# A change to a kernel

A Trainium2 kernel in raw Bass. Each change is traced through the code before it is run; then its result is given, and at the end why.

## The inputs

From the reference program:

~~~python
kernel_name = 'mk_flamingo_gated_d1_seqx_r4_d4fdd2'
~~~

The reference program's inputs, by name, type and shape:

~~~text
x: float32 [1, 2048, 256]
ctx_1024: float32 [1, 1601, 256]
g_xattn: float32 [1]
g_ffn: float32 [1]
L0_ffn_gate_w: float32 [256, 8]
L0_ffn_gate_b: float32 [8]
L0_ffn_expert_w: float32 [8, 256, 512]
L0_ffn_expert_b: float32 [8, 512]
L0_ffn_out_w: float32 [512, 256]
L0_ffn_out_b: float32 [256]
~~~

## The kernel

This version passes the check below. Parts that the changes do not touch are left out, as marked.

~~~python
from contextlib import ExitStack
import concourse.bass as bass
from concourse import mybir
ALU = mybir.AluOpType
ACT = mybir.ActivationFunctionType
F32 = mybir.dt.float32
F16 = mybir.dt.float16
I32 = mybir.dt.int32
AX_X = mybir.AxisListType.X
P = 128
BANK = 512
LN2 = 0.6931471805599453
PROB_SHIFT = 10 * LN2
CTX_SCALE = 2.0 ** 16
C_UNSCALE = 2.0 ** -16
W_SCALE = 2.0 ** 8
M_SCALE = 2.0 ** -8
OUT_UNSCALE = 2.0 ** -8
EPS = 1e-5
def bass_flamingo_gated_block(
    nc: bass.Bass,
    x: bass.AP,
    ctx_rows: bass.AP,
    ctx_cols: bass.AP,
    g_xattn: bass.AP,
    g_ffn: bass.AP,
    gate_w: bass.AP,
    gate_b: bass.AP,
    expert_wt: bass.AP,
    expert_bt: bass.AP,
    out_w: bass.AP,
    out_b: bass.AP,
    out: bass.AP,
):
    _, T, D = x.shape
    S = ctx_rows.shape[1]
    NE, H, _ = expert_wt.shape
    O = out_w.shape[1]
    NT = T // P
    NS = -(-S // P)
    NF = S // P
    REST = S - NF * P
    KD = D // P
    KH = H // P
    NC = T // BANK
    WS = 2
    NU = NE * KD
    WU = 4
    XG = 4
    NX = NT // XG
    POOL_T = T - BANK
    NSL = NT + NE - 1
    ROW = D + 3
    R_RS, R_NMR, R_ID = D, D + 1, D + 2
    ID_BITS = 3
    GROUP = 8
    NG_SLOT = -(-NSL // GROUP)
    NOBODY = 1 << 20
    REGION = P + T
    EMPTY0 = NE * REGION
    assert KD == 2 and NC == 4 and NS == NF + 1 and NF % 2 == 0 and D == O == 256 and NE == 1 << ID_BITS
    def below(i, n):
        return isinstance(i, int) and i < n
    with ExitStack() as stack:
        def sb(name, shape, dt):
            return stack.enter_context(nc.sbuf_tensor(name, shape, dt))
        def sem(name):
            return stack.enter_context(nc.semaphore(name))
        xr = sb("xr", [P, NT, ROW], F32)
        xt = xr[:, :, 0:D]
        xr_id = xr[:, :, :].bitcast(I32)[:, :, R_ID]
        ctx = sb("ctx", [P, NS, D], F32)
        prob = sb("prob", [P, 2, T], F32)
        ynorm = prob[:, :, :].rearrange("p b (t d) -> p (b t) d", d=D)
        wT = prob[:, :, :].rearrange("p b t -> p (b t)").bitcast(F16)[:, 0:WU * 2 * KH * P].rearrange(
            "p (u s c d) -> p u s c d", u=WU, s=2, c=KH)
        yT_hi = sb("yT_hi", [P, KD, T], F16)
        yT_lo = sb("yT_lo", [P, KD, T], F16)
        fold_hi, fold_lo = yT_hi, yT_lo
        cT_hi = sb("cT_hi", [P, NS, D], F16)
        cT_lo = sb("cT_lo", [P, NS, D], F16)
        ctxn_hi, ctxn_lo = cT_hi, cT_lo
        p_hi = sb("p_hi", [P, NS, T], F16)
        p_lo = sb("p_lo", [P, NS, T], F16)
        ow = p_lo[:, NF, :].bitcast(F32).rearrange("p (c o) -> p c o", c=KH)
        wT_late = [p[:, NF - KH:NF, :] for p in (p_hi, p_lo)]
        srt = p_lo[:, :, :].rearrange("p j t -> p (j t)")[:, 0:NSL * ROW * 2].bitcast(F32).rearrange("p (s w) -> p s w", w=ROW)
        srt_id = p_lo[:, :, :].rearrange("p j t -> p (j t)")[:, 0:NSL * ROW * 2].bitcast(I32).rearrange("p (s w) -> p s w", w=ROW)
        bias2 = p_hi[0:2, 0, 0:NE * O]
        assert NSL * ROW * 2 <= (NF - KH) * T and NU - WU <= NT and NU == NT
        stage = sb("stage", [P, KD * S], F32)
        ctxT = stage[:, :].rearrange("p (k s) -> p k s", k=KD)
        ew = stage[:, 0:WS * KH * D].rearrange("p (w c d) -> p w c d", w=WS, c=KH)
        late = ctx[:, :, :].rearrange("p j d -> p (j d)")
        y2 = late[:, 0:4 * D].rearrange("p (b d) -> p b d", b=4)
        y2T = late[:, 4 * D:8 * D].bitcast(F16).rearrange("p (b s k t) -> p b s k t", b=4, s=2, k=KD)
        bias_f = late[0:NE, 8 * D:9 * D]
        bias_hl = late[0:NE, 9 * D:10 * D].bitcast(F16).rearrange("e (s o) -> e s o", s=2)
        rest = 10 * D
        full = late[:, rest:rest + NE * NT].rearrange("p (e n) -> p e n", e=NE)
        before = late[:, rest + NE * NT:rest + NE * (NT + NE)].rearrange("p (e f) -> p e f", e=NE)
        rest += NE * (NT + NE)
        ended, begun, where = [late[:, rest + n * NSL * NE:rest + (n + 1) * NSL * NE].rearrange("p (s e) -> p s e", e=NE)
                               for n in range(3)]
        empty = sb("empty", [P, ROW], F32)
        empty_id = empty[:, :].bitcast(I32)[:, R_ID:R_ID + 1]
        ow_hi = sb("ow_hi", [P, KH, O], F16)
        ow_lo = sb("ow_lo", [P, KH, O], F16)
        eb = sb("eb", [P, KH, NE], F32)
        eb_hi = sb("eb_hi", [P, KH, NE], F16)
        eb_lo = sb("eb_lo", [P, KH, NE], F16)
        ob = sb("ob", [NE, O], F32)
        gw = sb("gw", [P, KD, NE], F32)
        gw_hi = sb("gw_hi", [P, KD, NE], F16)
        gw_lo = sb("gw_lo", [P, KD, NE], F16)
        gb = sb("gb", [P, NE], F32)
        gates = sb("gates", [P, 2], F32)
        tgates = sb("tgates", [P, 2], F32)
        gscale = sb("gscale", [P, 3], F32)
        ctxn = sb("ctxn", [P, D], F32)
        ident = sb("ident", [P, P], F32)
        ones16 = sb("ones16", [P, P], F16)
        lower16 = sb("lower16", [P, P], F16)
        desc = sb("desc", [P, NE], F32)
        count_i = sb("count_i", [P, NSL], I32)
        first_i = sb("first_i", [P, NE], I32)
        where_i = sb("where_i", [P, NSL, NE], I32)
        first = sb("first", [P, NE], F32)
        where0 = sb("where0", [P, NSL, NE], F32)
        id_unit = sb("id_unit", [P, NG_SLOT, GROUP], F32)
        slots = sb("slots", [P, NSL], F32)
        thr = sb("thr", [P, NT], F32)
        earlier = sb("earlier", [P, NE, NE], F32)
        eps = sb("eps", [P, 1], F32)
        spare = sb("spare", [P, 2], F32)
        held = sb("held", [P, 1], F32)
        stat6 = sb("stat6", [P, NT, 6], F32)
        stat2 = sb("stat2", [P, NT, 2], F32)
        sd = sb("sd", [P, NT], F32)
        rs = sb("rs", [P, NT], F32)
        newt = sb("newt", [P, NT], F32)
        nmr = sb("nmr", [P, NT], F32)
        cmax = sb("cmax", [P, NC], F32)
        smax = sb("smax", [P, NS], F32)
        nbias = sb("nbias", [P, NS], F32)
        zsum = sb("zsum", [P, NS], F32)
        rz = sb("rz", [P, NS], F32)
        bstat6 = sb("bstat6", [P, 2, 6], F32)
        bstat2 = sb("bstat2", [P, 2, 2], F32)
        bsd = sb("bsd", [P, 2], F32)
# ... lines 151 to 153 left out
        wmax = sb("wmax", [P, 1], F32)
        onehot = sb("onehot", [P, NT, NE], F16)
        seen = sb("seen", [P, NT + 1, NE], F16)
        placing = sb("placing", [P, NE], F32)
        place = sb("place", [P, NT], I32)
# ... lines 159 to 163 left out
        slot_ids = sb("slot_ids", [P, NG_SLOT], I32)
        end_row = sb("end_row", [P, NE], F32)
        slot_row = sb("slot_row", [P, NSL], I32)
        ps = stack.enter_context(nc.psum_tensor("ps", [P, 8, BANK], F32))
        C_BANKS, FOLD_BANKS, T_BANKS, G_BANK, R_BANK, BIAS_BANK = (7, 5), (2, 3, 4), (6, 0), 1, 0, 4
        logits_ps = ps[:, G_BANK, 0:NE]
        rank_ps = ps[:, R_BANK, 0:NE]
        count_ps = ps[:, G_BANK, NE:2 * NE]
        sorted_rows = nc.dram_tensor("sorted_rows", [NE * REGION + P, ROW], F32, kind="Internal").ap()
        def sems(text):
            return [sem(name) for name in text.split()]
        x_first = sem("x_first")
        x_loaded = [sem(f"x_loaded{g}") for g in range(NX)]
        ctxT_loaded = [sem(f"ctxT_loaded{g}") for g in range(3)]
        ew_loaded = [sem(f"ew_loaded{w}") for w in range(WS)]
        slot_loaded = [sem(f"slot_loaded{s}") for s in range(NSL)]
        ctx_loaded, small_loaded, ow_loaded, bias_loaded, bias_spread = sems(
            "ctx_loaded small_loaded ow_loaded bias_loaded bias_spread")
        emptied, sorted_out, padded, out_stored = sems("emptied sorted_out padded out_stored")
        ident_zeroed, eps_ready, ident_ready, consts_ready, empty_ready, iota_done = sems(
            "ident_zeroed eps_ready ident_ready consts_ready empty_ready iota_done")
        stat6_done, stat2_done, sd_ready, rs_done, nmr_done, y_act, y_dve, y_pool = sems(
            "stat6_done stat2_done sd_ready rs_done nmr_done y_act y_dve y_pool")
        tr_ready, tr_hi_done, tr_lo_done, cT_hi_done, cT_ready = sems(
            "tr_ready tr_hi_done tr_lo_done cT_hi_done cT_ready")
        tanh_done, gscale_ready, w_scaled, w_hi_done, w_ready = sems("tanh_done gscale_ready w_scaled w_hi_done w_ready")
        chunk_ready, cmax_done = sems("chunk_ready cmax_done")
        scores_ready, smax_done, nbias_ready, exp_done, p_hi_ready, p_lo_ready, p_lo_pool_ready = sems(
            "scores_ready smax_done nbias_ready exp_done p_hi_ready p_lo_ready p_lo_pool_ready")
        rz_ready, ctxn_done, ctxn_hi_done, ctxn_ready = sems("rz_ready ctxn_done ctxn_hi_done ctxn_ready")
        bias_acc, bias_step = sems("bias_acc bias_step")
        wT_scaled, wT_hi_done, wT_lo_done, fold_ready, fold_hi_done, fold_lo_done = sems(
            "wT_scaled wT_hi_done wT_lo_done fold_ready fold_hi_done fold_lo_done")
        c_ready, x1_done, b6_done, b2_done, bsd_ready, brs_done, bnmr_ready = sems(
            "c_ready x1_done b6_done b2_done bsd_ready brs_done bnmr_ready")
        y2_ready, y2T_ready, y2T_hi_done, y2T_lo_done = sems("y2_ready y2T_ready y2T_hi_done y2T_lo_done")
        logits_ready, lg_done, lmax_done, wsel_done, wmax_done, onehot_ready, seen_ready = sems(
            "logits_ready lg_done lmax_done wsel_done wmax_done onehot_ready seen_ready")
        rank_ready, place_added, place_masked, place_ready = sems("rank_ready place_added place_masked place_ready")
        counts_ready, route_step, slot_ids_ready, slot_row_ready = sems(
            "counts_ready route_step slot_ids_ready slot_row_ready")
        z_act, z_dve, zT_ready, zT_hi_done, zT_lo_done, o_ready, o_done = sems(
            "z_act z_dve zT_ready zT_hi_done zT_lo_done o_ready o_done")
        x_view = x.rearrange("a (p i) d -> p (a i) d", i=NT)
        out_rows = out.rearrange("a t d -> (a t) d")
        ctx_full = ctx_rows[:, 0:NF * P, :].rearrange("a (j p) d -> p (a j) d", p=P)
        ctx_rest = ctx_rows[0, NF * P:S, :]
        ctxT_view = ctx_cols.rearrange("(k p) s -> p k s", p=P)
        CT_CUTS = (0, 2 * P, 8 * P, S)
        def group_io(n):
            src = ps[:, 6 + n % 2, :].rearrange("p (k c) -> p k c", k=KD)
            return src, [t[:, :, 2 * n * P:2 * (n + 1) * P] for t in (yT_hi, yT_lo)]
        NG = NT // 2
        def weights(n, part):
            return wT[:, n, part, :, :] if below(n, WU) else wT_late[part][:, :, bass.ds((n - WU) * P, P)]
        block = stack.enter_context(nc.Block())
        @block.sync
        def _(sp):
            sp.dma_start(xt[:, 0:2, :], x_view[:, 0:2, :]).then_inc(x_first, 16)
            sp.dma_start(xt[:, 2:XG, :], x_view[:, 2:XG, :]).then_inc(x_loaded[0], 16)
            for g in range(1, NX):
                sp.dma_start(xt[:, XG * g:XG * (g + 1), :], x_view[:, XG * g:XG * (g + 1), :]).then_inc(x_loaded[g], 16)
            for g in range(1, 3):
                a, b = CT_CUTS[g:g + 2]
                sp.dma_start(ctxT[:, :, a:b], ctxT_view[:, :, a:b]).then_inc(ctxT_loaded[g], 16)
            sp.dma_start(gates[:, 0:1], g_xattn.rearrange("(a b) -> a b", a=1).broadcast_to([P, 1])).then_inc(small_loaded, 16)
            sp.dma_start(gates[:, 1:2], g_ffn.rearrange("(a b) -> a b", a=1).broadcast_to([P, 1])).then_inc(small_loaded, 16)
            sp.dma_start(gw[:, :, :], gate_w.rearrange("(k p) e -> p k e", p=P)).then_inc(small_loaded, 16)
            sp.dma_start(gb[:, :], gate_b.rearrange("(a e) -> a e", a=1).broadcast_to([P, NE])).then_inc(small_loaded, 16)
            sp.dma_start(eb[:, :, :], expert_bt.rearrange("(c p) e -> p c e", p=P)).then_inc(small_loaded, 16)
            sp.dma_start(ow, out_w.rearrange("(c p) o -> p c o", p=P)).then_inc(ow_loaded, 16)
            sp.dma_start(ctx[:, 0:NF, :], ctx_full).then_inc(ctx_loaded, 16)
            sp.dma_start(ctx[0:REST, NF, :], ctx_rest).then_inc(ctx_loaded, 16)
            sp.dma_start(ob[:, :], out_b.rearrange("(a o) -> a o", a=1).broadcast_to([NE, O])).then_inc(bias_loaded, 16)
            sp.wait_ge(cT_ready, NS)
            for e in range(NE):
                if e >= WS:
                    sp.wait_ge(wT_lo_done, KD * (e - WS + 1))
                sp.dma_start(ew[:, e % WS, :, :], expert_wt[e].rearrange("(c p) d -> p c d", p=P)).then_inc(ew_loaded[e % WS], 16)
            sp.wait_ge(empty_ready, 2)
            for e in range(NE + 1):
                sp.dma_start(sorted_rows[e * REGION:e * REGION + P, :], empty[:, :]).then_inc(padded, 16)
            sp.wait_ge(bias_step, 4)
            sp.wait_ge(c_ready, NT)
            for h in range(2):
                sp.dma_start(bias2[h:h + 1, :].rearrange("a (e o) -> a e o", e=NE),
                             bias_hl[:, h, :]).then_inc(bias_spread, 16)
            sp.wait_ge(slot_row_ready, 1)
            sp.wait_ge(sorted_out, 16 * NT)
            sp.wait_ge(padded, 16 * (NE + 1))
            for s in range(NSL):
                row = nc.sync.value_load(slot_row[0:1, s:s + 1], min_val=0, max_val=EMPTY0)
                sp.dma_start(srt[:, s, :], sorted_rows[bass.ds(row, P), :]).then_inc(slot_loaded[s], 16)
            sp.wait_ge(out_stored, 16 * NSL)
        @block.gpsimd
        def _(pool):
            nc.gpsimd.memset(eps[:, :], EPS).then_inc(eps_ready, 1)
            nc.gpsimd.memset(ident[:, :], 0.0).then_inc(ident_zeroed, 1)
            pool.wait_ge(ident_zeroed, 1)
            nc.gpsimd.affine_select(out=ident[:, :], in_=ident[:, :], compare_op=ALU.not_equal, fill=1.0,
                                    base=0, pattern=[[-1, P]], channel_multiplier=1).then_inc(ident_ready, 1)
            def split_columns(j, r):
                hi, lo = [t[:, j, :].rearrange("p (k c) -> p k c", k=KD)[:, :, 0:r] for t in (cT_hi, cT_lo)]
                src = ctxT[:, :, j * P:j * P + r]
                nc.gpsimd.tensor_copy(hi, src).then_inc(cT_hi_done, 1)
                pool.wait_ge(cT_hi_done, j + 1)
                nc.gpsimd.tensor_tensor(lo, src, hi, ALU.subtract).then_inc(cT_ready, 1)
            def norm_tiles(g):
                pool.wait_ge(nmr_done, g + 1)
                for i in range(XG * g + 2, XG * (g + 1)):
                    nc.gpsimd.tensor_scalar(ynorm[:, i, :], xt[:, i, :], rs[:, i:i + 1], nmr[:, i:i + 1],
                                            ALU.mult, ALU.add).then_inc(y_pool, 1)
            pool.wait_ge(ctxT_loaded[0], 16)
# ... lines 277 to 288 left out
            def normalise_context(j, b, r):
                hi = ctxn_hi[0:r, bass.ds(j, 1), :].rearrange("p a d -> p (a d)")
                lo = ctxn_lo[0:r, bass.ds(j, 1), :].rearrange("p a d -> p (a d)")
                pool.wait_ge(ctxn_done, j + 1)
                nc.gpsimd.tensor_copy(hi, ctxn[0:r, :]).then_inc(ctxn_hi_done, 1)
                pool.wait_ge(ctxn_hi_done, j + 1)
                nc.gpsimd.tensor_tensor(lo, ctxn[0:r, :], hi, ALU.subtract).then_inc(ctxn_ready, 1)
                pool.wait_ge(p_hi_ready, j + 1)
                nc.gpsimd.tensor_tensor(p_lo[0:r, bass.ds(j, 1), POOL_T:T].rearrange("p a t -> p (a t)"), prob[0:r, b, POOL_T:T],
                                        p_hi[0:r, bass.ds(j, 1), POOL_T:T].rearrange("p a t -> p (a t)"),
                                        ALU.subtract).then_inc(p_lo_pool_ready, 1)
            def constants():
# ... lines 301 to 325 left out
            def split_weight(n, whole, hi, lo):
                nc.gpsimd.tensor_scalar(whole, whole, W_SCALE, None, ALU.mult).then_inc(w_scaled, 1)
                pool.wait_ge(w_scaled, n + 1)
                nc.gpsimd.tensor_copy(hi, whole).then_inc(w_hi_done, 1)
                pool.wait_ge(w_hi_done, n + 1)
                nc.gpsimd.tensor_tensor(lo, whole, hi, ALU.subtract).then_inc(w_ready, 1)
            def split_out_w(c):
                split_weight(c, ow[:, c, :], ow_hi[:, c, :], ow_lo[:, c, :])
# ... lines 334 to 343 left out
            pool.wait_ge(small_loaded, 80)
            split_weight(KH, eb[:, :, :], eb_hi[:, :, :], eb_lo[:, :, :])
            split_weight(KH + 1, gw[:, :, :], gw_hi[:, :, :], gw_lo[:, :, :])
            nc.gpsimd.tensor_scalar(gb[:, :], gb[:, :], W_SCALE, None, ALU.mult).then_inc(w_ready, 1)
            normalise_context(5, 1, P)
            split_columns(10, P)
            normalise_context(6, 0, P)
            split_columns(11, P)
            normalise_context(7, 1, P)
            split_columns(NF, REST)
            with pool.Fori(4, NF // 2) as h:
                normalise_context(2 * h, 0, P)
                normalise_context(2 * h + 1, 1, P)
            normalise_context(NF, 0, REST)
            constants()
            def weight_low(n):
                unit = ew[:, n // KD % WS, :, n % KD * P:(n % KD + 1) * P]
                pool.wait_ge(wT_hi_done, n + 1)
                nc.gpsimd.tensor_scalar(unit, unit, W_SCALE, None, ALU.mult).then_inc(wT_scaled, 1)
                pool.wait_ge(wT_scaled, n + 1)
                nc.gpsimd.tensor_tensor(weights(n, 1), unit, weights(n, 0), ALU.subtract).then_inc(wT_lo_done, 1)
            def scatter(i):
                pool.wait_ge(place_ready, i + 1)
                pool.wait_ge(bnmr_ready, i + 1)
                nc.gpsimd.indirect_dma_start(sorted_rows, bass.IndirectOffsetOnAxis(ap=place[:, i:i + 1], axis=0),
                                             xr[:, i, :], None).then_inc(sorted_out, 16)
# ... lines 370 to 380 left out
        def _(act):
# ... lines 382 to 384 left out
            def root(g):
                act.wait_ge(stat2_done, XG * (g + 1))
                nc.scalar.activation(sd[:, XG * g:XG * (g + 1)], stat2[:, XG * g:XG * (g + 1), 1], ACT.Sqrt,
                                     bias=eps[:, 0:1]).then_inc(sd_ready, 1)
            def norm_tiles(g):
                act.wait_ge(nmr_done, g + 1)
                for i in range(XG * g, XG * g + 2):
                    nc.scalar.activation(ynorm[:, i, :], xt[:, i, :], ACT.Identity, bias=nmr[:, i:i + 1],
                                         scale=rs[:, i:i + 1]).then_inc(y_act, 1)
            def group_high(n):
                src, (hi, _) = group_io(n)
                act.wait_ge(tr_ready, n + 1)
                nc.scalar.activation(hi, src, ACT.Copy).then_inc(tr_hi_done, 1)
# ... lines 398 to 409 left out
            def softmax(j, b, r):
                act.wait_ge(nbias_ready, j + 1)
                if not below(j, 2):
                    act.wait_ge(p_lo_ready, j - 1)
                    act.wait_ge(p_lo_pool_ready, j - 1)
                nc.scalar.activation(prob[0:r, b, :], ps[0:r, 4 * b:4 * b + 4, :].rearrange("p a c -> p (a c)"), ACT.Exp,
                                     bias=nbias[0:r, bass.ds(j, 1)], accum_out=zsum[0:r, bass.ds(j, 1)]).then_inc(exp_done, 1)
                act.wait_ge(exp_done, j + 1)
                nc.scalar.activation(p_hi[0:r, bass.ds(j, 1), :].rearrange("p a t -> p (a t)"), prob[0:r, b, :],
                                     ACT.Copy).then_inc(p_hi_ready, 1)
            softmax(0, 0, P)
            softmax(1, 1, P)
            with act.Fori(1, NF // 2) as h:
                softmax(2 * h, 0, P)
                softmax(2 * h + 1, 1, P)
            act.wait_ge(w_ready, KH)
            softmax(NF, 0, REST)
            nc.scalar.activation(spare[:, 1:2], eps[:, 0:1], ACT.Sqrt)
            def weight_high(n, slot, k, uses):
                act.wait_ge(ew_loaded[slot], 16 * uses)
                if not below(n, WU):
                    act.wait_ge(c_ready, n - WU + 1)
                nc.scalar.activation(weights(n, 0), ew[:, slot, :, k * P:(k + 1) * P], ACT.Copy,
                                     scale=W_SCALE).then_inc(wT_hi_done, 1)
            def fold_hi_copy(n):
                e, k = n // KD, n % KD
                act.wait_ge(fold_ready, n + 1)
                nc.scalar.activation(fold_hi[:, k, e * O:(e + 1) * O], ps[:, FOLD_BANKS[n % 3], 0:O], ACT.Copy,
                                     scale=gscale[:, 1:2]).then_inc(fold_hi_done, 1)
            def y2T_out(i, b):
                act.wait_ge(y2T_ready, i + 1)
                if not below(i, 2):
                    act.wait_ge(logits_ready, i - 1)
                nc.scalar.activation(y2T[:, b, 0, :, :], ps[:, T_BANKS[0], 0:D].rearrange("p (k t) -> p k t", k=KD),
                                     ACT.Copy).then_inc(y2T_hi_done, 1)
            def norm2(i, b):
                act.wait_ge(b2_done, i + 1)
                nc.scalar.activation(bsd[:, b:b + 1], bstat2[:, b, 1:2], ACT.Sqrt, bias=eps[:, 0:1]).then_inc(bsd_ready, 1)
                act.wait_ge(bnmr_ready, i + 1)
                if not below(i, 2):
                    act.wait_ge(y2T_ready, i - 1)
                row = xr[:, bass.ds(i, 1), :].rearrange("p a d -> p (a d)")
                nc.scalar.activation(y2[:, b, :], row[:, 0:D], ACT.Identity, bias=row[:, R_NMR:R_NMR + 1],
                                     scale=row[:, R_RS:R_RS + 1]).then_inc(y2_ready, 1)
            def slot_norm(s):
                act.wait_ge(slot_loaded[s], 16)
                if s >= 4:
                    act.wait_ge(zT_ready, s - 3)
                nc.scalar.activation(y2[:, s % 4, :], srt[:, s, 0:D], ACT.Identity, bias=srt[:, s, R_NMR:R_NMR + 1],
                                     scale=srt[:, s, R_RS:R_RS + 1]).then_inc(z_act, 1)
            def slot_hi(s):
                act.wait_ge(zT_ready, s + 1)
                if s >= 4:
                    act.wait_ge(o_ready, s - 3)
                nc.scalar.activation(y2T[:, s % 4, 0, :, :], ps[:, T_BANKS[s % 2], 0:D].rearrange("p (k t) -> p k t", k=KD),
                                     ACT.Copy).then_inc(zT_hi_done, 1)
            act.wait_ge(ctxn_done, NS)
            act.wait_ge(p_lo_ready, NS)
            act.wait_ge(p_lo_pool_ready, NS)
            def step(s, u):
                y2T_out(s - 1, 1 - u)
                norm2(s, u)
# ... lines 472 to 496 left out
            for s in range(2, NSL):
                slot_hi(s)
                if s % 2 == 0 and s + 4 < NSL:
                    slot_norm(s + 4)
        @block.vector
        def _(dve):
            def aggregate(g):
                dve.wait_ge(stat6_done, XG * (g + 1))
                for i in range(XG * g, XG * (g + 1)):
                    nc.vector.bn_aggr(stat2[:, i, :], stat6[:, i, :]).then_inc(stat2_done, 1)
# ... lines 507 to 509 left out
                def statistic(h):
                    if g + 1 < NX:
                        i = XG * (g + 1) + h
                        nc.vector.bn_stats(stat6[:, i, :], xt[:, i, :]).then_inc(stat6_done, 1)
# ... lines 514 to 535 left out
            def group_low(n):
                src, (hi, lo) = group_io(n)
                dve.wait_ge(tr_hi_done, n + 1)
                nc.vector.tensor_tensor(lo, src, hi, ALU.subtract).then_inc(tr_lo_done, 1)
# ... lines 540 to 550 left out
            def chunk_max(c):
                dve.wait_ge(chunk_ready, c + 1)
                nc.vector.tensor_reduce(cmax[:, c:c + 1], ps[:, c, :], AX_X, ALU.max).then_inc(cmax_done, 1)
            chunk_max(0)
            chunk_max(1)
# ... lines 556 to 566 left out
            def row_max(j, b, r):
                dve.wait_ge(scores_ready, j)
                c = bass.ds(j, 1)
                nc.vector.tensor_reduce(smax[0:r, c], ps[0:r, 4 * b:4 * b + 4, :].rearrange("p a c -> p (a c)"), AX_X,
                                        ALU.max).then_inc(smax_done, 1)
                dve.wait_ge(smax_done, j + 1)
                nc.vector.tensor_scalar(nbias[0:r, c], smax[0:r, c], -1.0, PROB_SHIFT, ALU.mult, ALU.add).then_inc(nbias_ready, 1)
            def split_prob(j, b, r):
                c = bass.ds(j, 1)
                dve.wait_ge(exp_done, j + 1)
                nc.vector.reciprocal(rz[0:r, c], zsum[0:r, c]).then_inc(rz_ready, 1)
                dve.wait_ge(rz_ready, j + 1)
                if not below(j, 1):
                    dve.wait_ge(ctxn_ready, j)
                nc.vector.tensor_scalar(ctxn[0:r, :], ctx[0:r, c, :].rearrange("p a d -> p (a d)"), rz[0:r, c],
                                        gscale[0:r, 0:1], ALU.mult, ALU.mult).then_inc(ctxn_done, 1)
                dve.wait_ge(p_hi_ready, j + 1)
                nc.vector.tensor_tensor(p_lo[0:r, c, 0:POOL_T].rearrange("p a t -> p (a t)"), prob[0:r, b, 0:POOL_T],
                                        p_hi[0:r, c, 0:POOL_T].rearrange("p a t -> p (a t)"), ALU.subtract).then_inc(p_lo_ready, 1)
            row_max(1, 1, P)
            dve.wait_ge(ctx_loaded, 32)
# ... lines 588 to 597 left out
            def fold_lo_part(n):
                e, k = n // KD, n % KD
                dve.wait_ge(fold_hi_done, n + 1)
                w = slice(e * O, (e + 1) * O)
                nc.vector.scalar_tensor_tensor(out=fold_lo[:, k, w], in0=ps[:, FOLD_BANKS[n % 3], 0:O], scalar=gscale[:, 1:2],
                                               in1=fold_hi[:, k, w], op0=ALU.mult, op1=ALU.subtract).then_inc(fold_lo_done, 1)
            def folded_bias():
                dve.wait_ge(ctxn_done, NS)
                dve.wait_ge(bias_acc, 1)
                dve.wait_ge(bias_loaded, 16)
                nc.vector.scalar_tensor_tensor(out=bias_f, in0=ps[0:NE, BIAS_BANK, 0:O], scalar=C_UNSCALE, in1=ob[:, :],
                                               op0=ALU.mult, op1=ALU.add).then_inc(bias_step, 1)
                dve.wait_ge(bias_step, 1)
                nc.vector.tensor_scalar(bias_f, bias_f, gscale[0:NE, 2:3], None, ALU.mult).then_inc(bias_step, 1)
                dve.wait_ge(bias_step, 2)
                nc.vector.tensor_copy(bias_hl[:, 0, :], bias_f).then_inc(bias_step, 1)
                dve.wait_ge(bias_step, 3)
                nc.vector.tensor_tensor(bias_hl[:, 1, :], bias_f, bias_hl[:, 0, :], ALU.subtract).then_inc(bias_step, 1)
            def choose(i):
                last = not below(i, 1)
# ... lines 618 to 632 left out
                dve.wait_ge(wmax_done, i + 1)
                nc.vector.tensor_scalar(onehot[:, bass.ds(i, 1), :].rearrange("p a e -> p (a e)"), wsel[:, :], wmax[:, 0:1],
                                        None, ALU.is_equal).then_inc(onehot_ready, 1)
                dve.wait_ge(onehot_ready, i + 1)
                nc.vector.tensor_tensor(seen[:, bass.ds(i + 1, 1), :], seen[:, bass.ds(i, 1), :], onehot[:, bass.ds(i, 1), :],
                                        ALU.add).then_inc(seen_ready, 1)
            def place_add(i):
                dve.wait_ge(rank_ready, i + 1)
                nc.vector.tensor_tensor(placing[:, :], rank_ps, first[:, :], ALU.add).then_inc(place_added, 1)
            def place_mask(i):
                dve.wait_ge(place_added, i + 1)
                nc.vector.tensor_tensor(placing[:, :], placing[:, :], onehot[:, bass.ds(i, 1), :].rearrange("p a e -> p (a e)"),
                                        ALU.mult).then_inc(place_masked, 1)
            def place_sum(i):
                dve.wait_ge(place_masked, i + 1)
                with nc.allow_low_precision(reason="small whole numbers"):
                    nc.vector.tensor_reduce(place[:, bass.ds(i, 1)], placing[:, :], AX_X, ALU.add).then_inc(place_ready, 1)
            def residual(i, b):
                row = xr[:, bass.ds(i, 1), :].rearrange("p a d -> p (a d)")
                dve.wait_ge(c_ready, i + 1)
                nc.vector.scalar_tensor_tensor(out=row[:, 0:D], in0=ps[:, C_BANKS[b], 0:D], scalar=C_UNSCALE, in1=row[:, 0:D],
                                               op0=ALU.mult, op1=ALU.add).then_inc(x1_done, 1)
                dve.wait_ge(x1_done, i + 1)
                nc.vector.memset(held[:, :], 0.0)
                nc.vector.bn_stats(bstat6[:, b, :], row[:, 0:D]).then_inc(b6_done, 1)
                dve.wait_ge(b6_done, i + 1)
                nc.vector.memset(held[:, :], 0.0)
                nc.vector.bn_aggr(bstat2[:, b, :], bstat6[:, b, :]).then_inc(b2_done, 1)
            def residual_scale(i, b):
                row = xr[:, bass.ds(i, 1), :].rearrange("p a d -> p (a d)")
                dve.wait_ge(bsd_ready, i + 1)
                nc.vector.reciprocal(row[:, R_RS:R_RS + 1], bsd[:, b:b + 1]).then_inc(brs_done, 1)
                dve.wait_ge(brs_done, i + 1)
                nc.vector.scalar_tensor_tensor(out=row[:, R_NMR:R_NMR + 1], in0=bstat2[:, b, 0:1], scalar=-1.0,
                                               in1=row[:, R_RS:R_RS + 1], op0=ALU.mult, op1=ALU.mult).then_inc(bnmr_ready, 1)
            def y2T_low(i, b):
                dve.wait_ge(y2T_hi_done, i + 1)
                nc.vector.tensor_tensor(y2T[:, b, 1, :, :], ps[:, T_BANKS[0], 0:D].rearrange("p (k t) -> p k t", k=KD),
                                        y2T[:, b, 0, :, :], ALU.subtract).then_inc(y2T_lo_done, 1)
            def route():
                step = [0]
                def done(ins):
                    step[0] += 1
                    ins.then_inc(route_step, 1)
                def wait():
                    dve.wait_ge(route_step, step[0])
# ... lines 679 to 723 left out
            def slot_norm(s):
                dve.wait_ge(slot_loaded[s], 16)
                if s >= 4:
                    dve.wait_ge(zT_ready, s - 3)
                nc.vector.tensor_scalar(y2[:, s % 4, :], srt[:, s, 0:D], srt[:, s, R_RS:R_RS + 1], srt[:, s, R_NMR:R_NMR + 1],
                                        ALU.mult, ALU.add).then_inc(z_dve, 1)
            def slot_lo(s):
                dve.wait_ge(zT_hi_done, s + 1)
                nc.vector.tensor_tensor(y2T[:, s % 4, 1, :, :], ps[:, T_BANKS[s % 2], 0:D].rearrange("p (k t) -> p k t", k=KD),
                                        y2T[:, s % 4, 0, :, :], ALU.subtract).then_inc(zT_lo_done, 1)
            def slot_sum(s):
                dve.wait_ge(o_ready, s + 1)
                if s % 2 == 0:
                    dve.wait_ge(z_act, s // 2 + 1)
                nc.vector.scalar_tensor_tensor(out=srt[:, s, 0:D], in0=ps[:, C_BANKS[s % 2], 0:O], scalar=OUT_UNSCALE,
                                               in1=srt[:, s, 0:D], op0=ALU.mult, op1=ALU.add).then_inc(o_done, 1)
            def step(s, u):
                choose(s - 2)
                y2T_low(s - 1, 1 - u)
                residual(s, u)
                residual_scale(s, u)
# ... lines 745 to 750 left out
            dve.wait_ge(consts_ready, 8 + NE + GROUP + 1)
            dve.wait_ge(w_ready, KH + 3)
            residual(2, 0)
            residual_scale(2, 0)
# ... lines 755 to 780 left out
            for s in range(4, NSL):
                slot_sum(s - 4)
                slot_lo(s)
                if s % 2 == 1 and s + 4 < NSL:
                    slot_norm(s + 4)
            for s in range(NSL - 4, NSL):
                slot_sum(s)
        @block.tensor
        def _(pe):
            def transposes(n):
                bank = ps[:, 6 + n % 2, :]
                if n >= 2:
                    pe.wait_ge(tr_hi_done, n - 1)
# ... lines 794 to 799 left out
                for k in range(KD):
                    for h in range(2):
                        ins = nc.tensor.transpose(bank[:, (2 * k + h) * P:(2 * k + h + 1) * P],
                                                  ynorm[:, 2 * n + h, k * P:(k + 1) * P], ident[:, :])
                ins.then_inc(tr_ready, 1)
            def score_products(j, b, r, chunks):
                for k in range(KD):
                    for part, others in ((cT_hi, (yT_hi, yT_lo)), (cT_lo, (yT_hi,))):
                        w = part[:, bass.ds(j, 1), :].rearrange("p a d -> p (a d)")[:, k * P:k * P + r]
                        for other in others:
                            for c in chunks:
                                first = k == 0 and part is cT_hi and other is yT_hi
                                last = k == KD - 1 and part is cT_lo
                                ins = nc.tensor.matmul(ps[0:r, 4 * b + c, :], w, other[:, k, c * BANK:(c + 1) * BANK],
                                                       start=first, stop=last)
                return ins
            def scores(j, b, r):
                pe.wait_ge(cT_ready, j + 1)
                pe.wait_ge(exp_done, j - 1)
                score_products(j, b, r, range(NC)).then_inc(scores_ready, 1)
            def first_scores(j, c):
                pe.wait_ge(tr_hi_done, NG if j == 1 and c >= 2 else 2 * c + 2)
                pe.wait_ge(tr_lo_done, NG if j == 1 and c >= 2 else 2 * c + 2)
                pe.wait_ge(cT_ready, j + 1)
                ins = score_products(j, j, P, [c])
                if j == 0:
                    ins.then_inc(chunk_ready, 1)
                elif c == NC - 1:
                    ins.then_inc(scores_ready, 1)
            def keep_warm(n):
                with pe.Fori(0, n // KH):
                    for c in range(KH):
                        nc.tensor.transpose(ps[:, 5, c * P:(c + 1) * P], ident[:, :], ident[:, :])
            pe.wait_ge(ident_ready, 1)
            pe.wait_ge(x_first, 16)
# ... lines 835 to 850 left out
            first_scores(1, 2)
            first_scores(1, 3)
            with pe.Fori(1, NF // 2) as h:
                scores(2 * h, 0, P)
                scores(2 * h + 1, 1, P)
            scores(NF, 0, REST)
            def fold_products(n):
                pe.wait_ge(wT_lo_done, n + 1)
                if n >= 3:
                    pe.wait_ge(fold_lo_done, n - 2)
                m = 0
                for c in range(KH):
                    for part, other in ((0, ow_hi), (0, ow_lo), (1, ow_hi)):
                        ins = nc.tensor.matmul(ps[:, FOLD_BANKS[n % 3], 0:O], weights(n, part)[:, c, :], other[:, c, :],
                                               start=m == 0, stop=m == 3 * KH - 1)
                        m += 1
                ins.then_inc(fold_ready, 1)
            def bias_products():
                m = 0
                for c in range(KH):
                    for part, other in ((eb_hi, ow_hi), (eb_hi, ow_lo), (eb_lo, ow_hi)):
                        ins = nc.tensor.matmul(ps[0:NE, BIAS_BANK, 0:O], part[:, c, :], other[:, c, :],
                                               start=m == 0, stop=m == 3 * KH - 1)
                        m += 1
                ins.then_inc(bias_acc, 1)
            def attend(i, b, tiles):
                if 0 in tiles and not below(i, 2):
                    pe.wait_ge(x1_done, i - 1)
                for j in tiles:
                    r = P if j < NF else REST
                    for m, (left, right) in enumerate(((p_hi, ctxn_hi), (p_hi, ctxn_lo), (p_lo, ctxn_hi))):
                        ins = nc.tensor.matmul(ps[:, C_BANKS[b], 0:D], left[0:r, j, bass.ds(i * P, P)], right[0:r, j, :],
                                               start=j == 0 and m == 0, stop=j == NS - 1 and m == 2)
                if NS - 1 in tiles:
                    ins.then_inc(c_ready, 1)
            def y2_transposes(i, b):
                pe.wait_ge(y2_ready, i + 1)
                if not below(i, 1):
                    pe.wait_ge(y2T_lo_done, i)
                for k in range(KD):
                    ins = nc.tensor.transpose(ps[:, T_BANKS[0], k * P:(k + 1) * P], y2[:, b, k * P:(k + 1) * P], ident[:, :])
                ins.then_inc(y2T_ready, 1)
            def logits(i, b):
                pe.wait_ge(y2T_lo_done, i + 1)
                if not below(i, 1):
                    pe.wait_ge(lg_done, i)
                m = 0
                for k in range(KD):
                    for part, other in ((0, gw_hi), (0, gw_lo), (1, gw_hi)):
                        ins = nc.tensor.matmul(logits_ps, y2T[:, b, part, k, :], other[:, k, :], start=m == 0, stop=m == 3 * KD - 1)
                        m += 1
                ins.then_inc(logits_ready, 1)
            def ranks(i):
                pe.wait_ge(seen_ready, i + 1)
                if not below(i, 1):
                    pe.wait_ge(place_added, i)
                nc.tensor.matmul(rank_ps, lower16[:, :], onehot[:, bass.ds(i, 1), :].rearrange("p a e -> p (a e)"),
                                 start=True, stop=False)
                nc.tensor.matmul(rank_ps, ones16[:, :], seen[:, bass.ds(i, 1), :].rearrange("p a e -> p (a e)"),
                                 start=False, stop=True).then_inc(rank_ready, 1)
            def counts():
                pe.wait_ge(seen_ready, NT)
                nc.tensor.matmul(count_ps, ones16[:, :], seen[:, NT, :], start=True, stop=True).then_inc(counts_ready, 1)
            EARLY = NF - 1
            pe.wait_ge(exp_done, NF)
            pe.wait_ge(w_ready, KH + 3)
            bias_products()
            pe.wait_ge(p_lo_ready, EARLY)
            pe.wait_ge(p_lo_pool_ready, EARLY)
            pe.wait_ge(ctxn_ready, EARLY)
            attend(0, 0, range(EARLY))
            attend(1, 1, range(EARLY))
            pe.wait_ge(p_lo_ready, NS)
            pe.wait_ge(p_lo_pool_ready, NS)
            pe.wait_ge(ctxn_ready, NS)
            attend(0, 0, range(EARLY, NS))
            attend(1, 1, range(EARLY, NS))
            def step(s, u):
                attend(s, u, range(4))
                ranks(s - 3)
                logits(s - 2, u)
                attend(s, u, range(4, 10))
                y2_transposes(s - 1, 1 - u)
                attend(s, u, range(10, NS))
            attend(2, 0, range(7))
            y2_transposes(0, 0)
            attend(2, 0, range(7, NS))
            logits(0, 0)
            y2_transposes(1, 1)
            attend(3, 1, range(5))
            logits(1, 1)
            attend(3, 1, range(5, 8))
            ranks(0)
            attend(3, 1, range(8, 10))
            y2_transposes(2, 0)
            attend(3, 1, range(10, NS))
            with pe.Fori(1, NT // 4) as h:
                for m in range(4):
                    step(4 * h + m, m % 2)
            fold_products(0)
            ranks(NT - 3)
            logits(NT - 2, 0)
            fold_products(1)
            pe.wait_ge(bias_step, 1)
            fold_products(2)
            y2_transposes(NT - 1, 1)
            ranks(NT - 2)
            fold_products(3)
            logits(NT - 1, 1)
            fold_products(4)
            fold_products(5)
            ranks(NT - 1)
            counts()
            for n in range(6, NU - 2):
                fold_products(n)
            def slot_transposes(s):
                pe.wait_ge(z_dve if s % 2 else z_act, s // 2 + 1)
                if s >= 2:
                    pe.wait_ge(zT_lo_done, s - 1)
                for k in range(KD):
                    ins = nc.tensor.transpose(ps[:, T_BANKS[s % 2], k * P:(k + 1) * P], y2[:, s % 4, k * P:(k + 1) * P], ident[:, :])
                ins.then_inc(zT_ready, 1)
            def slot_products(s):
                off = ((ids[s // GROUP] >> (ID_BITS * (s % GROUP))) & (NE - 1)) * O
                if s >= 2:
                    pe.wait_ge(o_done, s - 1)
                dst = ps[:, C_BANKS[s % 2], 0:O]
                nc.tensor.matmul(dst, ones16[0:2, :], bias2[:, bass.ds(off, O)], start=True, stop=False)
                pe.wait_ge(zT_lo_done, s + 1)
                m = 0
                for k in range(KD):
                    for part, other in ((0, fold_hi), (0, fold_lo), (1, fold_hi)):
                        ins = nc.tensor.matmul(dst, y2T[:, s % 4, part, k, :], other[:, k, bass.ds(off, O)],
                                               start=False, stop=m == 3 * KD - 1)
                        m += 1
                ins.then_inc(o_ready, 1)
            pe.wait_ge(slot_ids_ready, 1)
            ids = [nc.tensor.value_load(slot_ids[0:1, g:g + 1], min_val=0, max_val=(1 << ID_BITS * GROUP) - 1)
                   for g in range(NG_SLOT)]
            slot_transposes(0)
# ... lines 991 to 1003 left out
_INS = [('x', None), ('ctx_1024', None), ('ctx_1024', (2, 1, 0)), ('g_xattn', None), ('g_ffn', None), ('L0_ffn_gate_w', None),
        ('L0_ffn_gate_b', None), ('L0_ffn_expert_w', (0, 2, 1)), ('L0_ffn_expert_b', (1, 0)), ('L0_ffn_out_w', None),
        ('L0_ffn_out_b', None)]
_OUTS = [((1, 2048, 256), 'float32')]
def kernel(**inputs):
# ... lines 1009 to 1014 left out
    for name, order in _INS:
        a = _np.asarray(inputs[name])
        if order is not None:
            a = a.transpose(order)
            name = name + "_t"
        a = _np.ascontiguousarray(a)
        if name == "ctx_1024_t":
            a = a.reshape(a.shape[0:2])
        arrays[f"in_{name}_dram"] = a
        args.append(nc.dram_tensor(f"in_{name}_dram", a.shape, _mybir.dt.from_np(a.dtype), kind="ExternalInput").ap())
    for i, (shape, dtype) in enumerate(_OUTS):
        dt = _mybir.dt.from_np(_np.dtype(dtype))
        args.append(nc.dram_tensor(f"out_{i}_dram", shape, dt, kind="ExternalOutput").ap())
# ... lines 1028 to 1032 left out
~~~

## The check

Each version is built for the chip and then run in the instruction-level simulator with its race detector on. The run must end, and the outputs must be finite and agree with the reference within bounds. A version can fail by a data race, a semaphore race, a deadlock, NaN or inf, wrong values, a read of memory that it has not written, or a refusal by the build. The simulator fills memory that was never written with NaN and refuses most reads of bytes that still belong to an earlier tile.

## Change 1, to the kernel above

~~~diff
--- before.py
+++ after.py
@@ -40,6 +40,8 @@
     NS = -(-S // P)
     NF = S // P
     REST = S - NF * P
+    SPARE = P - REST
+    LEFT = REST - SPARE
     KD = D // P
     KH = H // P
     NC = T // BANK
@@ -58,6 +60,7 @@
     NOBODY = 1 << 20
     REGION = P + T
     EMPTY0 = NE * REGION
+    assert 0 < LEFT and REST + LEFT <= P
     assert KD == 2 and NC == 4 and NS == NF + 1 and NF % 2 == 0 and D == O == 256 and NE == 1 << ID_BITS
     def below(i, n):
         return isinstance(i, int) and i < n
@@ -117,6 +120,7 @@
         gates = sb("gates", [P, 2], F32)
         tgates = sb("tgates", [P, 2], F32)
         gscale = sb("gscale", [P, 3], F32)
+        ctxn_rest = sb("ctxn_rest", [P, D], F16)
         ctxn = sb("ctxn", [P, D], F32)
         ident = sb("ident", [P, P], F32)
         ones16 = sb("ones16", [P, P], F16)
@@ -191,7 +195,7 @@
         scores_ready, smax_done, nbias_ready, exp_done, p_hi_ready, p_lo_ready, p_lo_pool_ready = sems(
             "scores_ready smax_done nbias_ready exp_done p_hi_ready p_lo_ready p_lo_pool_ready")
         rz_ready, ctxn_done, ctxn_hi_done, ctxn_ready = sems("rz_ready ctxn_done ctxn_hi_done ctxn_ready")
-        bias_acc, bias_step = sems("bias_acc bias_step")
+        bias_acc, bias_step, rest_ready = sems("bias_acc bias_step rest_ready")
         wT_scaled, wT_hi_done, wT_lo_done, fold_ready, fold_hi_done, fold_lo_done = sems(
             "wT_scaled wT_hi_done wT_lo_done fold_ready fold_hi_done fold_lo_done")
         c_ready, x1_done, b6_done, b2_done, bsd_ready, brs_done, bnmr_ready = sems(
@@ -236,10 +240,21 @@
             sp.dma_start(ctx[0:REST, NF, :], ctx_rest).then_inc(ctx_loaded, 16)
             sp.dma_start(ob[:, :], out_b.rearrange("(a o) -> a o", a=1).broadcast_to([NE, O])).then_inc(bias_loaded, 16)
             sp.wait_ge(cT_ready, NS)
-            for e in range(NE):
-                if e >= WS:
-                    sp.wait_ge(wT_lo_done, KD * (e - WS + 1))
+            def load_expert(e):
                 sp.dma_start(ew[:, e % WS, :, :], expert_wt[e].rearrange("(c p) d -> p c d", p=P)).then_inc(ew_loaded[e % WS], 16)
+            for e in range(WS):
+                load_expert(e)
+            sp.wait_ge(p_hi_ready, NS)
+            sp.wait_ge(w_ready, KH)
+            sp.dma_start(p_hi[REST:P, NF, :], p_hi[0:SPARE, NF, :]).then_inc(rest_ready, 16)
+            sp.dma_start(p_lo[REST:REST + LEFT, NF, :], p_hi[SPARE:REST, NF, :]).then_inc(rest_ready, 16)
+            sp.wait_ge(ctxn_ready, NS)
+            sp.dma_start(ctxn_hi[REST:P, NF, :], ctxn_lo[0:SPARE, NF, :]).then_inc(rest_ready, 16)
+            sp.dma_start(ctxn_rest[0:REST, :], ctxn_hi[0:REST, NF, :]).then_inc(rest_ready, 16)
+            sp.dma_start(ctxn_rest[REST:REST + LEFT, :], ctxn_lo[SPARE:REST, NF, :]).then_inc(rest_ready, 16)
+            for e in range(WS, NE):
+                sp.wait_ge(wT_lo_done, KD * (e - WS + 1))
+                load_expert(e)
             sp.wait_ge(empty_ready, 2)
             for e in range(NE + 1):
                 sp.dma_start(sorted_rows[e * REGION:e * REGION + P, :], empty[:, :]).then_inc(padded, 16)
@@ -878,9 +893,12 @@
                     pe.wait_ge(x1_done, i - 1)
                 for j in tiles:
                     r = P if j < NF else REST
-                    for m, (left, right) in enumerate(((p_hi, ctxn_hi), (p_hi, ctxn_lo), (p_lo, ctxn_hi))):
-                        ins = nc.tensor.matmul(ps[:, C_BANKS[b], 0:D], left[0:r, j, bass.ds(i * P, P)], right[0:r, j, :],
-                                               start=j == 0 and m == 0, stop=j == NS - 1 and m == 2)
+                    products = [(p_hi, ctxn_hi[0:r, j, :]), (p_hi, ctxn_lo[0:r, j, :]), (p_lo, ctxn_hi[0:r, j, :])]
+                    if j == NF and not below(i, 2):
+                        products = [(p_hi, ctxn_hi[:, j, :]), (p_lo, ctxn_rest[0:REST + LEFT, :])]
+                    for m, (left, right) in enumerate(products):
+                        ins = nc.tensor.matmul(ps[:, C_BANKS[b], 0:D], left[0:right.shape[0], j, bass.ds(i * P, P)], right,
+                                               start=j == 0 and m == 0, stop=j == NS - 1 and m == len(products) - 1)
                 if NS - 1 in tiles:
                     ins.then_inc(c_ready, 1)
             def y2_transposes(i, b):
@@ -934,6 +952,7 @@
                 attend(s, u, range(10, NS))
             attend(2, 0, range(7))
             y2_transposes(0, 0)
+            pe.wait_ge(rest_ready, 80)
             attend(2, 0, range(7, NS))
             logits(0, 0)
             y2_transposes(1, 1)
~~~

### Trace

1. The hunks, in order.
- Constants `SPARE = P - REST` and `LEFT = REST - SPARE`, plus `assert 0 < LEFT and REST + LEFT <= P`.
- New SBUF tensor `ctxn_rest` [128, 256] F16, 512 bytes per partition.
- New semaphore `rest_ready`.
- SP: the expert loop becomes `load_expert`, called for e = 0, 1. Then come waits on `p_hi_ready`, `w_ready` and `ctxn_ready` around five SBUF-to-SBUF DMAs, then experts 2 to 7.
- `attend`: for `j == NF` and tiles from 2 on, three products become two, with 128 and REST+LEFT rows.
- PE: `pe.wait_ge(rest_ready, 80)` before `attend(2, 0, range(7, NS))`.

2. Shapes. T = 2048 gives NT = 16. `ow` views one `p_lo` row as 1024 fp32 = KH·256, so KH = 4. The next `split_columns` call after `split_columns(11, P)` is `split_columns(NF, REST)`, so NF = 12 and NS = 13. S is the second dimension of `ctx_1024`, 1601; the new assert holds for REST from 65 to 85. S = 1601 gives REST = 65, SPARE = 63, LEFT = 2, used below. An S outside that range would stop the build at the assert; the algebra stays general in REST.

3. Is there space for 512 more bytes? With REST = 65, in bytes per partition:
- `xr` 16576, `ctx` 13312, `prob` 16384, `yT` 16384, `cT` 13312, `p_hi` and `p_lo` 106496, `stage` 12808: 195272.
- `empty` 1036, `ow_hi/lo` 4096, `eb` set 256, `ob` 1024, `gw` set 128, gates and `gb` 60, `ctxn` 1024, `ident`, `ones16` and `lower16` 1024: 203920.
- Routing constants `desc` to `earlier` 2168, and `eps` to `slot_row` about 1844: about 207932.

With `ctxn_rest` the printed total is about 208444. The Trainium skill's SBUF page gives about 208 KiB usable, 212992 bytes. About 4.5 KB remains for the eight omitted declaration lines and for any padding. Those sit among tensors of tens to hundreds of bytes, so it likely fits, though the total cannot be closed.

4. Is the algebra right? The old tail sum over 65 rows is p_hi·c_hi + p_hi·c_lo + p_lo·c_hi.
- New product 1 uses all 128 rows. Rows 0–64 give p_hi·c_hi. Rows 65–127 hold `p_hi[0:SPARE]` against `ctxn_lo[0:SPARE]`, which is p_hi·c_lo for rows 0–62.
- New product 2 uses 67 rows. Rows 0–64 are `p_lo` against `ctxn_rest[0:REST]` = c_hi. Rows 65–66 of `p_lo` hold `p_hi[SPARE:REST]` (63, 64) against `ctxn_lo[63:65]`.

Each term appears once. The copies are F16 to F16, hence exact, and row counts match on both sides of each DMA: 63, 2, 63, 65, 2. The sum is unchanged apart from order.

5. Sources of the first two DMAs. `p_hi[0:REST, NF, :]` is written by ACT in `softmax(NF, 0, REST)`, which makes the 13th `p_hi_ready`. SP waits for `NS` = 13, so both reads follow the write. The destination `p_hi[REST:P, NF, :]` has no other printed user: `bias2` is row 0 and `wT_late` covers rows 8–11. Source and destination partitions are disjoint.

6. Does writing `p_lo[65:67, NF]` destroy `ow`? `ow` fills that row on all partitions. Its last readers are the subtracts in `split_weight(c, ...)`, which increment `w_ready` for n = 0 to 3; `w_scaled` counts n + 1 in order, so the fourth increment belongs to c = 3. SP's `sp.wait_ge(w_ready, KH)` closes this. Later DVE and Pool writes to the row go to partitions 0:REST only, so the concurrent DMA at 65–66 shares no byte with them. `srt` takes 23·259·2 = 11914 halfwords, ending in row 5. No overlap.

7. Does `ctxn_hi[REST:P, NF, :]` still hold live score weights? `ctxn_hi` is `cT_hi`, and the full 128 partitions feed `scores(NF, 0, REST)`. The chain is: last score matmul → `scores_ready` → DVE max and bias → `exp_done` → DVE `ctxn_done` → Pool `ctxn_ready`. The skill's TensorE page has matmuls start and end in program order, so the last one's increment covers all. SP waits `ctxn_ready` = 13 before the third DMA, which closes the write-after-read. The same wait covers the reads of `ctxn_lo` and `ctxn_hi` rows 0–64, since the Pool low subtract follows `ctxn_hi_done` 13.

8. Are the PE reads covered? Tiles 0 and 1 keep the old products, `below(i, 2)` being true, and read only partitions 0–64; the DMAs write 65 upward or `ctxn_rest`. Tile 2's `range(7)` does not reach j = 12. Then the wait for 80 = 5·16 needs all five DMAs in full, whatever their completion order; no intermediate value is used. Every later `attend` on the single PE stream follows it. In the Fori, `below(register, 2)` is false, so `not below` is true, which is right because the loop starts at s = 4. Tile 3 takes the new branch too.

9. Were all contracted rows written? Product 1: `p_hi` 0–64 by ACT, 65–127 by DMA 1; `ctxn_hi` 0–64 by Pool, 65–127 by DMA 3. Product 2: `p_lo` 0–64 by DVE columns 0:POOL_T and Pool columns POOL_T:T, both awaited by PE with counts NS; rows 65–66 by DMA 2; `ctxn_rest` 0–64 by DMA 4 and 65–66 by DMA 5. No NaN row is left.

10. Accumulation and operand legality. `right` is a two-dimensional slice, so in the new tail `right.shape[0]` is 128 or 67, matching `left`. Operands start at partition 0, F16 both sides, output 256 columns in one bank. `start` is unchanged at j = 0. `stop` falls at m = 1 for the new tail and m = 2 for the old. `ins` is the last tail product, so `c_ready` still fires once per tile.

11. Could the reordered SP stream deadlock? `load_expert(0)` and `(1)` still precede the new waits. `p_hi_ready` 13, `w_ready` 4 and `ctxn_ready` 13 depend on softmax, context normalisation and weight splitting. ACT reaches `weight_high` after those softmaxes, and Pool runs `normalise_context(NF, ...)` before `weight_low`. None of the three needs experts 2 to 7, padding or `c_ready`. PE already waited for `ctxn_ready` NS before tile 2, so SP's condition is met independently of PE's new wait. For e = 2 to 7 the guard stays `KD * (e - WS + 1)`: 2, 4, up to 12. The `ew` slots are protected as before.

12. Are later overwrites ordered? No printed line writes row NF of `p_hi`, `p_lo`, `ctxn_hi` or `ctxn_lo` after the DMAs. `wT` reuses `prob`, which the DMAs do not read. The omitted `constants` lines are not guessed at.

13. Weighing. The riskiest access is the DMA into `p_lo[REST:REST + LEFT, NF, :]`, bytes formerly of `ow`; `sp.wait_ge(w_ready, KH)` closes it, and `pe.wait_ge(rest_ready, 80)` closes the read side. Residual doubt lies in the space total. The forecast is that the version passes.

Verdict before the run: it passes the check (chance of passing: 88 in 100).

### Result

The version passed the check.

## Why change 1 passed

A near version deadlocked:

~~~text
DeadlockException: Deadlock detected!
simulate(): machine quiescent with 58 timeline(s) still parked — deadlock:
  core 0 I-1040: parked on SemWait { wait: SyncWait { sync_type: semaphore, id: 196, ant_name: Some("y2T_ready"), wait_mode: sem_ge_imm, wait_value: Some(2), wait_reg: None }, receive_overhead_ns: 8 }
  core 0 I-1647: parked on SemWait { wait: SyncWait { sync_type: semaphore, id: 188, ant_name: Some("c_ready"), wait_mode: sem_ge_imm, wait_value: Some(3), wait_reg: None }, receive_overhead_ns: 7 }
[cut]
~~~

From that version to this one:

~~~diff
--- before.py
+++ after.py
@@ -241,11 +241,8 @@
             sp.dma_start(ob[:, :], out_b.rearrange("(a o) -> a o", a=1).broadcast_to([NE, O])).then_inc(bias_loaded, 16)
             sp.wait_ge(cT_ready, NS)
-            for e in range(NE):
-                if e >= WS:
-                    sp.wait_ge(wT_lo_done, KD * (e - WS + 1))
+            def load_expert(e):
                 sp.dma_start(ew[:, e % WS, :, :], expert_wt[e].rearrange("(c p) d -> p c d", p=P)).then_inc(ew_loaded[e % WS], 16)
-            sp.wait_ge(empty_ready, 2)
-            for e in range(NE + 1):
-                sp.dma_start(sorted_rows[e * REGION:e * REGION + P, :], empty[:, :]).then_inc(padded, 16)
+            for e in range(WS):
+                load_expert(e)
             sp.wait_ge(p_hi_ready, NS)
             sp.wait_ge(w_ready, KH)
@@ -256,4 +253,10 @@
             sp.dma_start(ctxn_rest[0:REST, :], ctxn_hi[0:REST, NF, :]).then_inc(rest_ready, 16)
             sp.dma_start(ctxn_rest[REST:REST + LEFT, :], ctxn_lo[SPARE:REST, NF, :]).then_inc(rest_ready, 16)
+            for e in range(WS, NE):
+                sp.wait_ge(wT_lo_done, KD * (e - WS + 1))
+                load_expert(e)
+            sp.wait_ge(empty_ready, 2)
+            for e in range(NE + 1):
+                sp.dma_start(sorted_rows[e * REGION:e * REGION + P, :], empty[:, :]).then_inc(padded, 16)
             sp.wait_ge(bias_step, 4)
             sp.wait_ge(c_ready, NT)
~~~

The easiest break was the place of the five tail copies on SP's queue. Tile 2 on PE now stops at `pe.wait_ge(rest_ready, 80)`, so SP must reach all five DMAs without needing tile 2. In the passing version, of the expert loads, only `load_expert(0)` and `load_expert(1)` precede them, and the waits in between (`p_hi_ready`, `w_ready`, `ctxn_ready`) rest on softmax, context normalisation and splitting work alone.

The near version ran the whole expert loop, and the `empty_ready` wait, first. There e = 5 waits for `wT_lo_done` 8, so n = 6 and 7. `weight_high(6)` waits for `c_ready` 6 − 4 + 1 = 3, which is tile 2's increment. Tile 2 waits for `rest_ready`, whose DMAs sit behind that loop on SP: a cycle on every schedule.

The message shows `c_ready` parked at 3 and `y2T_ready` at 2; the second `y2T_ready` comes from `y2_transposes(1, 1)`, queued behind PE's blocked wait. The parked instructions' engines are not named: likely DVE's `residual(2, 0)` and ACT's `y2T_out(1, ...)`. ACT's order is left out, so SP may stop before e = 5. Moving `for e in range(WS, NE)` below the copies removes the cycle. The rule comes from the code: SP's queue is in order, so a wait holds everything after it.

On a chip. No chip run of this version is shown, and a pass in the simulator leaves that open.

The trace in hindsight. The forecast was right. Step 11 decided it: the waits before the copies need neither "experts 2 to 7, padding or `c_ready`", exactly the edge that closed the near version's cycle. It did not write out that cycle (`wT_lo_done` 8, `c_ready` 3, `rest_ready` 80), though the printed lines allow it. Step 12 is too wide where it says that no printed line writes row NF after the DMAs: the subtracts in `split_prob` and `normalise_context` may write `p_lo[0:REST, NF, :]` after the first DMAs are issued. They do no harm because, as step 6 says, they stay in partitions 0:REST and none of the five DMAs reads or writes those bytes of `p_lo`. Recounted: REST 65 to 85, printed SBUF total 208444 with about 4,400 bytes left, `srt` 11914 halfwords, five increments making 80. Step 2 inferred NF = 12 and took S = 1601 from the inputs; step 3 could not close its total over left-out declarations. The result settles the doubt about the space; step 12's unseen `constants` caused no failure in this run.

To carry over. When a change makes PE wait for DMAs issued from SP, follow every wait ahead of those DMAs on SP's queue back through the other engines, and check that none needs an increment that PE gives only after its new wait.
